# Graph attention: the ELU exponential and layer-norm stage deferred by one group on ScalarE and VectorE, with its own step semaphore, a third peeled trip and a moved empty-row flag

A Trainium2 kernel in raw Bass, reviewed for correctness before it was run.

## The reference

~~~python
import numpy as np
import jax
import jax.numpy as jnp
def _softmax(x, axis=-1):
    return jax.nn.softmax(x, axis=axis)
def _gelu(x):
    return jax.nn.gelu(x, approximate=True)
def _silu(x):
    return jax.nn.silu(x)
def _sigmoid(x):
    return jax.nn.sigmoid(x)
def _layernorm(x, axis=-1, eps=1e-05):
    m = jnp.mean(x, axis=axis, keepdims=True)
    v = jnp.var(x, axis=axis, keepdims=True)
    return (x - m) / jnp.sqrt(v + eps)
def _scatter_add(tgt, idx, src, axis=0):
    return tgt.at[idx].add(src)
def _segment_sum(src, seg, n):
    return jax.ops.segment_sum(src, seg, n)
kernel_name = 'mk_adj_resnorm_d1_adj_r2_bf0363'
def setup_inputs(seed: int=0):
    np.random.seed(seed)
    _w = jnp.asarray
    def _rec_inputs():
        import jax
        import jax.numpy as jnp
        _gk = jax.random.key(seed)
        x = -0.000929 + 1 * jax.random.normal(jax.random.fold_in(_gk, 1), (8192, 128), jnp.float32)
        _a = jax.random.bernoulli(jax.random.fold_in(_gk, 2), 0.000244141, (8192, 8192))
        adj = _a.astype(jnp.int32)
        return (x, adj)
    x, adj = _rec_inputs()
    def _L0_gnn_setup():
        import jax, jax.numpy as jnp
        import numpy as np
        N = 4096
        D_IN = 128
        D_OUT = 128
        ALPHA = 0.2
        NEG = -9000000000000000.0
        key = jax.random.key(seed)
        k1, k2, k3, k4 = jax.random.split(key, 4)
        input = jax.random.normal(k1, (N, D_IN), dtype=jnp.float32)
        adj = jax.random.randint(k2, (N, N), 0, 2, dtype=jnp.int32)
        lim_w = 1.414 * np.sqrt(6.0 / (D_IN + D_OUT))
        W = jax.random.uniform(k3, (D_IN, D_OUT), jnp.float32, -lim_w, lim_w)
        lim_a = 1.414 * np.sqrt(6.0 / (2 * D_OUT + 1))
        a = jax.random.uniform(k4, (2 * D_OUT, 1), jnp.float32, -lim_a, lim_a)
        return {'input': input, 'adj': adj, 'W': W, 'a': a}
    _L0_gnn_all = _L0_gnn_setup()
    _L0_gnn_in = {k: v for k, v in _L0_gnn_all.items() if k in ('W', 'a')}
    del _L0_gnn_all
    return {'x': x, 'adj': adj, 'L0_gnn_W': _L0_gnn_in['W'], 'L0_gnn_a': _L0_gnn_in['a']}
def reference(x, adj, L0_gnn_W, L0_gnn_a):
    import jax
    import jax.numpy as jnp
    def _L0_gnn_ref(input, adj, W, a):
        import jax, jax.numpy as jnp
        import numpy as np
        N = 4096
        D_IN = 128
        D_OUT = 128
        ALPHA = 0.2
        NEG = -9000000000000000.0
        h = input @ W
        a1 = a[:D_OUT, 0]
        a2 = a[D_OUT:, 0]
        e = (h @ a1)[:, None] + (h @ a2)[None, :]
        e = jnp.where(e > 0, e, ALPHA * e)
        e = jnp.where(adj > 0, e, NEG)
        attention = jax.nn.softmax(e, axis=1)
        h_prime = attention @ h
        return jax.nn.elu(h_prime)
    x = _layernorm(x + _L0_gnn_ref(x, adj, L0_gnn_W, L0_gnn_a), axis=-1)
    return x
_drawn_inputs = setup_inputs
def setup_inputs(seed=0):
    import zlib
    import numpy as np
    out = dict(_drawn_inputs(seed))
    spreads = {}
    factors = {}
    for name, (base, spread) in spreads.items():
        noise = np.random.default_rng([zlib.crc32(name.encode()), seed]).standard_normal(out[name].shape)
        drawn = base * np.exp(spread * noise) if base else spread * noise
        out[name] = jnp.asarray(drawn.astype(out[name].dtype))
    for name, factor in factors.items():
        out[name] = (out[name] * factor).astype(out[name].dtype)
    return out
~~~

## The kernel before

This version passed the check below.

Parts that the change does not touch are left out, as marked.

~~~python
from contextlib import ExitStack
import concourse.bass as bass
from concourse import mybir
SLOTS = 10
CHUNKS = 3
NEG = -9000000000000000.0
ALPHA = 0.2
EPS = 1e-5
class Steps:
    def __init__(self, eng, sem):
        self.eng, self.sem, self.n = eng, sem, 0
    def after(self, instruction):
        self.n += 1
        instruction.then_inc(self.sem, 1)
        self.eng.wait_ge(self.sem, self.n)
def hold(eng, sem, value, spare):
    eng.wait_ge(sem, value)
    eng.sem_inc(spare, 1)
def graph_attention(nc, x, adj, W, a, out):
    fp32, i32, u32, bf16 = mybir.dt.float32, mybir.dt.int32, mybir.dt.uint32, mybir.dt.bfloat16
    ACT, ALU, AX = mybir.ActivationFunctionType, mybir.AluOpType, mybir.AxisListType
    N, D = x.shape
    P = 128
    assert D == P and adj.shape[0] == N and adj.shape[1] == N
    TILES = N // P
    EDGES = CHUNKS * P
    HALF = N // 2
    BITS = 8
    FOLD = HALF // BITS
    assert FOLD == 512
    PAIR = 2
    GROUPS = 2
    BODY = PAIR * GROUPS
    BODIES = TILES // BODY
    HALVES = 2 * BODY
    LOAD_SLOTS = 4
    CAND = 2 * 8 * BITS
    PC = PAIR * CHUNKS
    ROW_COL, START_COL = SLOTS, SLOTS + 1
    SENT = SLOTS + 2
# ... lines 41 to 43 left out
    with ExitStack() as stack:
        sb = lambda name, shape, dt: stack.enter_context(nc.sbuf_tensor(name, shape, dt))
        ps = lambda name, shape, dt: stack.enter_context(nc.psum_tensor(name, shape, dt))
        sem = lambda name: stack.enter_context(nc.semaphore(name))
# ... lines 48 to 115 left out
        z = sb("z", [P, PAIR, D], fp32)
        z_neg = sb("z_neg", [P, PAIR, D], fp32)
        z_exp = sb("z_exp", [P, PAIR, D], fp32)
        elu = sb("elu", [P, PAIR, D], fp32)
        y = sb("y", [P, PAIR, D], fp32)
# ... lines 121 to 126 left out
        newton2 = sb("newton2", [P, PAIR], fp32)
        y_out = sb("y_out", [P, GROUPS, PAIR, D], fp32)
        n_bad_f = sb("n_bad_f", [P, 1], fp32)
        n_bad = sb("n_bad", [1, 1], i32)
# ... lines 131 to 171 left out
        loaded = [sem(f"loaded{s}") for s in range(LOAD_SLOTS)]
        gathered = [sem(f"gathered{g}") for g in range(GROUPS)]
        out_stored = [sem(f"out_stored{g}") for g in range(GROUPS)]
        iotas_ready = sem("iotas_ready")
        v_const = sem("v_const")
        consts_ready = sem("consts_ready")
        w_turned = sem("w_turned")
        wt_ready = sem("wt_ready")
        wa_made = sem("wa_made")
        x_summed = sem("x_summed")
        x_mean_ready = sem("x_mean_ready")
        h_mean_made = sem("h_mean_made")
        squared = sem("squared")
        folded = sem("folded")
        picked = sem("picked")
        listed = sem("listed")
        v_front = sem("v_front")
        v_back = sem("v_back")
        starts_made = sem("starts_made")
        routed = sem("routed")
        edges_filled = sem("edges_filled")
        indexed = sem("indexed")
        t_ready = sem("t_ready")
        t_sent = sem("t_sent")
        scored = sem("scored")
        weighed = sem("weighed")
        shared = sem("shared")
        share_sent = sem("share_sent")
        spread_ready = sem("spread_ready")
        summed = sem("summed")
        x_att_ready = sem("x_att_ready")
        h_made = sem("h_made")
        elu_in = sem("elu_in")
        elu_exp = sem("elu_exp")
        out_ready = sem("out_ready")
        bad_counted = sem("bad_counted")
        bad_summed = sem("bad_summed")
        n_bad_ready = sem("n_bad_ready")
        v_rows = sem("v_rows")
        v_row = sem("v_row")
        row_to_pe = sem("row_to_pe")
        pe_to_row = sem("pe_to_row")
        row_picked = sem("row_picked")
        row_loaded = sem("row_loaded")
        row_to_act = sem("row_to_act")
        act_to_row = sem("act_to_row")
        row_done = sem("row_done")
        row_stored = sem("row_stored")
        sp_spare, pool_spare, act_spare, pe_spare, dve_spare = [
            sem(f"{e}_spare") for e in ("sp", "pool", "act", "pe", "dve")]
        def bodies(eng, body):
            body(0, True, False)
            body(1, True, True)
            with eng.Fori(2, BODIES) as i:
                body(i, True, True)
            body(BODIES, False, True)
        first = lambda i: isinstance(i, int) and i == 0
        with nc.Block() as block:
            @block.sync
            def _(sp):
                nc.sync.dma_start(W_sb[:], W).then_inc(weights_loaded, 16)
                with nc.allow_non_contiguous_dma(reason="256 numbers, one per partition"):
                    nc.sync.dma_start(a_sb[:, 0:1], a[D:2 * D, :]).then_inc(weights_loaded, 16)
                    nc.sync.dma_start(a_sb[:, 1:2], a[0:D, :]).then_inc(weights_loaded, 16)
                Q = TILES // 4
                for q in range(4):
                    nc.sync.dma_start(x_sb[:, q * Q:(q + 1) * Q, :],
                                      x_tiles[:, q * Q:(q + 1) * Q, :]).then_inc(x_loaded[q], 16)
                def body(i, front, back):
                    if not front:
                        return
                    for h in range(HALVES):
                        if not (first(i) and h < LOAD_SLOTS):
                            sp.wait_ge(squared, i * HALVES + (h + 1 - LOAD_SLOTS))
                        tile = adj_tiles[bass.ds(i * BODY + h // 2, 1), :, (h % 2) * HALF:(h % 2 + 1) * HALF]
                        nc.sync.dma_start(adj_sb[:, h % LOAD_SLOTS, :], tile.rearrange("o p c -> (o p) c")
                                          ).then_inc(loaded[h % LOAD_SLOTS], 16)
                bodies(sp, body)
                for g in range(GROUPS):
                    sp.wait_ge(out_stored[g], 16 * BODIES)
                sp.wait_ge(n_bad_ready, 1)
                n = sp.value_load(n_bad[0:1, 0:1], min_val=0, max_val=N)
                with sp.If(n > 0):
                    with sp.Fori(0, n) as r:
                        hold(sp, row_picked, r + 1, sp_spare)
                        row = sp.value_load(this_row[0:1, 0:1], min_val=0, max_val=N - 1)
                        nc.sync.dma_start(adj_row[:], adj[bass.ds(row, 1), :].rearrange(
                            "o (c q) -> (o c) q", q=P)).then_inc(row_loaded, 16)
                        nc.sync.dma_start(x_row[:], x[bass.ds(row, 1), :]).then_inc(row_loaded, 16)
                        hold(sp, row_done, r + 1, sp_spare)
                        nc.sync.dma_start(out[bass.ds(row, 1), :], r_out[:]).then_inc(row_stored, 16)
                        hold(sp, row_stored, (r + 1) * 16, sp_spare)
            @block.gpsimd
            def _(pool):
# ... lines 266 to 275 left out
                pool.wait_ge(consts_ready, 1)
                def body(i, front, back):
                    if not front:
                        return
                    for g in range(GROUPS):
                        hold(pool, indexed, i * GROUPS + (g + 1), pool_spare)
                        if not first(i):
                            hold(pool, summed, i * GROUPS + (g + 1 - GROUPS), pool_spare)
                        for c in range(PC):
                            nc.gpsimd.indirect_dma_start(
                                out=nb[:, g, c, :], out_offset=None, in_=x[:, :],
                                in_offset=bass.IndirectOffsetOnAxis(ap=index[:, g, c:c + 1], axis=0),
                                bounds_check=N - 1, oob_is_err=False).then_inc(gathered[g], 16)
                bodies(pool, body)
            @block.scalar
            def _(act):
                act.wait_ge(w_turned, 1)
                nc.scalar.copy(WT_sb[:], misc[:, 0:P]).then_inc(wt_ready, 1)
                def body(i, front, back):
                    def do_square(g, q):
                        h = g * 2 * PAIR + q
                        act.wait_ge(loaded[h % LOAD_SLOTS], i * (16 * HALVES // LOAD_SLOTS)
                                    + 16 * (h // LOAD_SLOTS + 1))
                        if not (first(i) and h < 2):
                            act.wait_ge(folded, i * HALVES + (h - 1))
                        if q == 0 and not first(i):
                            act.wait_ge(listed, i * GROUPS + (g + 1 - GROUPS))
                        nc.scalar.activation(square[:, h % 2, :], adj_sb[:, h % LOAD_SLOTS, :], ACT.Square,
                                             accum_out=half_sum[:, h:h + 1]).then_inc(squared, 1)
                    def store(i_of, g):
                        act.wait_ge(out_ready, i_of * GROUPS + (g + 1))
                        nc.scalar.dma_start(out_tiles[:, bass.ds(i_of * BODY + g * PAIR, PAIR), :],
                                            y_out[:, g, :, :]).then_inc(out_stored[g], 16)
                    for g in range(GROUPS):
                        if front:
                            do_square(g, 0)
                            do_square(g, 1)
                        if back:
                            if g > 0:
                                store(i - 1, g - 1)
                            elif not (isinstance(i, int) and i == 1):
                                store(i - 2, GROUPS - 1)
                            act.wait_ge(scored, (i - 1) * GROUPS + (g + 1))
                            nc.scalar.activation(weight[:], score_e[:], ACT.Exp).then_inc(weighed, 1)
                        if front:
                            do_square(g, 2)
                            do_square(g, 3)
                        if back:
                            act.wait_ge(elu_in, (i - 1) * GROUPS + (g + 1))
                            nc.scalar.activation(z_exp[:], z_neg[:], ACT.Exp).then_inc(elu_exp, 1)
                    if not front:
                        store(i - 1, GROUPS - 1)
                bodies(act, body)
                act.wait_ge(n_bad_ready, 1)
                n = act.value_load(n_bad[0:1, 0:1], min_val=0, max_val=N)
                with act.If(n > 0):
                    with act.Fori(0, n) as r:
                        hold(act, row_to_act, r * 2 + 1, act_spare)
                        nc.scalar.activation(r_w[:], r_e[:], ACT.Exp, bias=r_negmax_bc[:, 0:1],
                                             accum_out=r_wsum[:]).then_inc(act_to_row, 1)
                        hold(act, row_to_act, r * 2 + 2, act_spare)
                        nc.scalar.activation(r_zexp[:], r_zneg[:], ACT.Exp).then_inc(act_to_row, 1)
            @block.tensor
            def _(pe):
                pe.wait_ge(weights_loaded, 48)
                pe.wait_ge(consts_ready, 1)
                nc.tensor.transpose(misc[:, 0:P], W_sb[:], ident[:]).then_inc(w_turned, 1)
                pe.wait_ge(wt_ready, 1)
                for k in range(2):
                    last = nc.tensor.matmul(misc[:, P + k * D:P + (k + 1) * D], a_bc[:, k, :], WT_sb[:],
                                            start=True, stop=True)
                last.then_inc(wa_made, 1)
                for t in range(TILES):
# ... lines 349 to 353 left out
                pe.wait_ge(x_mean_ready, 1)
                nc.tensor.matmul(h_ps[:, 0, 0:D], x_mean_bc[:], W_sb[:], start=True, stop=True
                                 ).then_inc(h_mean_made, 1)
                def body(i, front, back):
                    def do_fold(g, q):
                        h = g * 2 * PAIR + q
                        pe.wait_ge(squared, i * HALVES + (h + 1))
                        if not (first(i) and h < LOAD_SLOTS):
                            pe.wait_ge(picked, i * HALVES + (h + 1 - LOAD_SLOTS))
                        for b in range(BITS):
# ... lines 364 to 366 left out
                        last.then_inc(folded, 1)
                    for g in range(GROUPS):
                        n_front, n_back = i * GROUPS + (g + 1), (i - 1) * GROUPS + (g + 1)
                        if front:
                            do_fold(g, 0)
                        if back:
                            pe.wait_ge(t_ready, n_back)
                            for t in range(PAIR):
# ... lines 375 to 378 left out
                            last.then_inc(t_sent, 1)
                        if front:
                            do_fold(g, 1)
                            do_fold(g, 2)
                        if back:
                            pe.wait_ge(shared, n_back)
                            for c in range(PC):
                                last = nc.tensor.matmul(
                                    share_ps[:, c, :],
                                    row_edge[:, g, c // CHUNKS, (c % CHUNKS) * P:(c % CHUNKS + 1) * P],
                                    share[:, c // CHUNKS, :], start=True, stop=True)
                            last.then_inc(share_sent, 1)
                        if front:
                            do_fold(g, 3)
                        if back:
                            pe.wait_ge(spread_ready, n_back)
                            for t in range(PAIR):
# ... lines 396 to 399 left out
                            last.then_inc(summed, 1)
                        if front:
                            pe.wait_ge(listed, n_front)
                            nc.tensor.matmul(starts_ps, before[:], found[:], start=True, stop=True
                                             ).then_inc(starts_made, 1)
                        if back:
                            pe.wait_ge(x_att_ready, n_back)
                            for t in range(PAIR):
# ... lines 408 to 424 left out
                with pe.If(n > 0):
                    with pe.Fori(0, n) as r:
# ... lines 427 to 448 left out
                        hold(pe, row_to_pe, r * 6 + 6, pe_spare)
                        nc.tensor.matmul(h_ps[0:1, 0, 0:D], r_x[:], W_sb[:], start=True, stop=True
                                         ).then_inc(pe_to_row, 1)
                        hold(pe, row_done, r + 1, pe_spare)
            @block.vector
            def _(dve):
                s = Steps(dve, v_const)
                nc.vector.memset(nb[:], 0.0)
                nc.vector.memset(ones[:], 1.0)
                for b in range(BITS):
                    nc.vector.memset(bit_mask[:, b:b + 1], 1 << b)
                dve.wait_ge(iotas_ready, 7)
                s.after(nc.vector.tensor_scalar(ident[:], offset[:], 0.0, None, ALU.is_equal))
                for b in range(BITS):
                    last = nc.vector.tensor_scalar(bit_ident[:, b, :], ident[:], float(1 << b), None, ALU.mult)
                s.after(last)
                dve.wait_ge(weights_loaded, 48)
                nc.vector.tensor_scalar(before[:], offset[:], 0.0, None, ALU.is_gt)
                nc.vector.tensor_copy(sent[:, :, ROW_COL], row_id[:, 0:1].to_broadcast([P, PAIR]))
                for k in range(2):
                    last = nc.vector.tensor_scalar(a_bc[:, k, :], ones[:], a_sb[:, k:k + 1], None, ALU.mult)
                last.then_inc(consts_ready, 1)
                dve.wait_ge(wa_made, 1)
                nc.vector.tensor_copy(wa_bc[:].rearrange("p k c -> p (k c)"), misc[:, P:3 * P])
                dve.wait_ge(x_summed, 1)
                s.after(nc.vector.tensor_scalar(x_mean[:], x_att_ps[:, 0, 0:1], 1.0 / N, None, ALU.mult))
                nc.vector.tensor_scalar(x_mean_bc[:], ones[:], x_mean[:, 0:1], None, ALU.mult
                                        ).then_inc(x_mean_ready, 1)
                dve.wait_ge(h_mean_made, 1)
                s.after(nc.vector.tensor_copy(h_mean[:], h_ps[:, 0, 0:D]))
                def body(i, front, back):
                    for g in range(GROUPS):
                        if front:
                            dve.sem_clear(v_front)
                        if back:
                            dve.sem_clear(v_back)
                        f, v = Steps(dve, v_front), Steps(dve, v_back)
                        n = (i - 1) * GROUPS + (g + 1)
                        def pick(q):
                            h = g * 2 * PAIR + q
# ... lines 489 to 492 left out
                        def lists():
                            cols = [P, 2 * PAIR * 8, BITS]
                            split = lambda t: t.rearrange("p t (c b) -> p (t c) b", b=BITS)
                            dve.wait_ge(picked, i * HALVES + (g + 1) * 2 * PAIR)
                            f.after(nc.vector.tensor_copy(top_int[:], top_map[:]))
# ... lines 498 to 509 left out
                                f.after(nc.vector.match_replace(cand_rest[:, t, :], code[:, t, 0:8],
                                                                cand[:, t, :], 0.0))
                                last = nc.vector.max(code[:, t, 8:16], cand_rest[:, t, :])
                            f.after(last)
                            nc.vector.tensor_scalar(cap[:, g, :, :], code[:, :, 0:SLOTS], 1e30, NEG,
                                                    ALU.mult, ALU.add)
                            nc.vector.tensor_copy(sent[:, :, 0:SLOTS], code[:, :, 0:SLOTS])
                            nc.vector.tensor_tensor(
                                expected[:], half_sum[:, g * 2 * PAIR:(g + 1) * 2 * PAIR:2],
                                half_sum[:, g * 2 * PAIR + 1:(g + 1) * 2 * PAIR:2], ALU.add)
                            f.after(nc.vector.tensor_scalar(is_code[:], code[:, :, 0:SLOTS], 0.0, None, ALU.is_gt))
                            nc.vector.reduce_sum(found[:], is_code[:], AX.X).then_inc(listed, 1)
                        def route():
                            dve.wait_ge(starts_made, i * GROUPS + (g + 1))
                            nc.vector.tensor_copy(sent[:, :, START_COL], starts_ps)
                            nc.vector.tensor_scalar(empty[:, g, :], found[:], 0.0, None, ALU.is_equal)
                            nc.vector.tensor_tensor(short[:], found[:], expected[:], ALU.not_equal)
                            f.after(nc.vector.tensor_tensor(ends[:], starts_ps, found[:], ALU.add))
                            for t in range(PAIR):
                                last = nc.vector.tensor_scalar(row_edge[:, g, t, :], edge_iota[:],
                                                               sent[:, t, START_COL:START_COL + 1], None, ALU.is_ge)
                            f.after(last)
                            for t in range(PAIR):
                                last = nc.vector.scalar_tensor_tensor(row_edge[:, g, t, :], edge_iota[:],
                                                                      ends[:, t:t + 1], row_edge[:, g, t, :],
                                                                      ALU.is_lt, ALU.mult)
                            last.then_inc(routed, 1)
                            f.after(nc.vector.tensor_scalar(over[:], ends[:], float(EDGES), None, ALU.is_gt))
                            nc.vector.tensor_tensor(bad[:, bass.ds(i * BODY + g * PAIR, PAIR)], short[:],
                                                    over[:], ALU.max)
                        def indices():
                            slots = [P, PC, SLOTS]
                            dve.wait_ge(edges_filled, i * GROUPS + (g + 1))
                            f.after(nc.vector.tensor_copy(edge_in[:], edge_in_ps))
                            f.after(nc.vector.tensor_tensor(slot_of[:], edge_id[:], edge_in[:, :, START_COL],
                                                            ALU.subtract))
                            f.after(nc.vector.tensor_tensor(at_slot[:, g, :, :],
                                                            slot_iota[:].unsqueeze(1).to_broadcast(slots),
                                                            slot_of[:].unsqueeze(2).to_broadcast(slots),
                                                            ALU.is_equal))
                            f.after(nc.vector.tensor_tensor(own_code[:], edge_in[:, :, 0:SLOTS],
                                                            at_slot[:, g, :, :], ALU.mult))
                            f.after(nc.vector.reduce_sum(edge_code[:], own_code[:], AX.X))
                            if not first(i):
                                dve.wait_ge(gathered[g], i * (16 * PC))
                            nc.vector.tensor_scalar(index[:, g, :], edge_code[:], -1.0, float(N),
                                                    ALU.mult, ALU.add).then_inc(indexed, 1)
                            big = [P, PC, P]
                            nc.vector.tensor_tensor(edge_row[:, g, :, :], row_iota[:].unsqueeze(1).to_broadcast(big),
                                                    edge_in[:, :, ROW_COL:ROW_COL + 1].to_broadcast(big),
                                                    ALU.is_equal)
                        def neighbour_scores():
                            mine = bass.ds((i - 1) * BODY + g * PAIR, PAIR)
                            v.after(nc.vector.tensor_tensor(x_wa[:], x_sb[:, mine, :],
                                                            wa_bc[:, 1:2, :].to_broadcast([P, PAIR, D]), ALU.mult))
                            nc.vector.reduce_sum(s_row[:], x_wa[:], AX.X)
                            dve.wait_ge(gathered[g], i * (16 * PC))
                            for c in range(PC):
                                last = nc.vector.tensor_tensor_reduce(
                                    out=dot[:, c, :], in0=nb[:, g, c, :], in1=wa_bc[:, 0, :], scale=1.0, scalar=0.0,
                                    op0=ALU.mult, op1=ALU.add, accum_out=t_edge[:, c:c + 1])
                            v.after(last)
                            nc.vector.tensor_tensor(t_slot[:], at_slot[:, g, :, :],
                                                    t_edge[:].unsqueeze(2).to_broadcast([P, PC, SLOTS]),
                                                    ALU.mult).then_inc(t_ready, 1)
                        def scores():
# ... lines 576 to 582 left out
                            v.after(nc.vector.reduce_max(row_max[:], score_l[:], AX.X))
                            nc.vector.tensor_tensor(score_e[:], score_l[:],
                                                    row_max[:].unsqueeze(2).to_broadcast(slots),
                                                    ALU.subtract).then_inc(scored, 1)
                        def weights():
                            dve.wait_ge(weighed, n)
                            v.after(nc.vector.reduce_sum(w_sum[:], weight[:], AX.X))
                            v.after(nc.vector.reciprocal(w_inv[:], w_sum[:]))
                            nc.vector.tensor_tensor(share[:], weight[:],
                                                    w_inv[:].unsqueeze(2).to_broadcast([P, PAIR, SLOTS]),
                                                    ALU.mult).then_inc(shared, 1)
                        def spread_weights():
                            dve.wait_ge(share_sent, n)
                            v.after(nc.vector.tensor_tensor(own_share[:], share_ps, at_slot[:, g, :, :], ALU.mult))
                            v.after(nc.vector.reduce_sum(edge_w[:], own_share[:], AX.X))
                            nc.vector.tensor_tensor(spread[:], edge_row[:, g, :, :],
                                                    edge_w[:].unsqueeze(2).to_broadcast([P, PC, P]),
                                                    ALU.mult).then_inc(spread_ready, 1)
                        def copy_sums():
                            dve.wait_ge(summed, n)
                            nc.vector.tensor_copy(x_att[:], x_att_ps[:, :, 0:P]).then_inc(x_att_ready, 1)
                        def elu_parts():
                            dve.wait_ge(h_made, n)
                            for t in range(PAIR):
                                last = nc.vector.scalar_tensor_tensor(z[:, t, :], h_mean[:], empty[:, g, t:t + 1],
                                                                      h_ps[:, t, 0:D], ALU.mult, ALU.add)
                            v.after(last)
                            nc.vector.tensor_scalar(z_neg[:], z[:], 0.0, None, ALU.min).then_inc(elu_in, 1)
                        def finish():
                            dve.wait_ge(elu_exp, n)
                            v.after(nc.vector.scalar_tensor_tensor(elu[:], z[:], 0.0, z_exp[:], ALU.max, ALU.add))
                            mine = bass.ds((i - 1) * BODY + g * PAIR, PAIR)
                            v.after(nc.vector.scalar_tensor_tensor(y[:], elu[:], -1.0, x_sb[:, mine, :],
                                                                   ALU.add, ALU.add))
                            norm(v, y, [(y[:, t, :], stats[:, t, :], mean_var[:, t, :]) for t in range(PAIR)],
                                 mean_var[:, :, 1], var_eps[:], guess_i[:], rstd[:], newton[:], newton2[:])
                            if not (isinstance(i, int) and i == 1):
                                dve.wait_ge(out_stored[g], (i - 1) * 16)
                            for t in range(PAIR):
                                last = nc.vector.tensor_scalar(y_out[:, g, t, :], y[:, t, :],
                                                               mean_var[:, t, 0:1], rstd[:, t:t + 1],
                                                               ALU.subtract, ALU.mult)
                            last.then_inc(out_ready, 1)
                        if front:
                            pick(0)
                        if back:
                            neighbour_scores()
                        if front:
                            pick(1)
                        if back:
                            scores()
                        if front:
                            pick(2)
                        if back:
                            weights()
                        if front:
                            pick(3)
                        if back:
                            spread_weights()
                        if front:
                            lists()
                        if back:
                            copy_sums()
                        if front:
                            route()
                        if back:
                            elu_parts()
                        if front:
                            indices()
                        if back:
                            finish()
                def norm(v, y, parts, var, var_e, guess, inv, t1, t2):
                    for part, st, mv in parts:
                        last = nc.vector.bn_stats(st, part)
                    v.after(last)
                    for part, st, mv in parts:
                        last = nc.vector.bn_aggr(mv, st)
                    v.after(last)
                    v.after(nc.vector.tensor_scalar(var_e, var, EPS, None, ALU.add))
                    v.after(nc.vector.tensor_scalar(guess, var_e.bitcast(i32), 1, None, ALU.logical_shift_right))
                    v.after(nc.vector.tensor_scalar(inv.bitcast(i32), guess, -1.0, float(0x5f3759df),
                                                    ALU.mult, ALU.add))
                    for _ in range(3):
                        v.after(nc.vector.tensor_tensor(t1, inv, inv, ALU.mult))
                        v.after(nc.vector.scalar_tensor_tensor(t2, t1, -0.5, var_e, ALU.mult, ALU.mult))
                        v.after(nc.vector.scalar_tensor_tensor(inv, t2, 1.5, inv, ALU.add, ALU.mult))
                bodies(dve, body)
                dve.wait_ge(indexed, BODIES * GROUPS)
                nc.vector.tensor_tensor(key[:], bad[:], row_id[:], ALU.mult)
                nc.vector.reduce_sum(n_bad_f[:], bad[:], AX.X).then_inc(bad_counted, 1)
# ... lines 673 to 675 left out
                n = dve.value_load(n_bad[0:1, 0:1], min_val=0, max_val=N)
                with dve.If(n > 0):
                    product = adj_sb[:, 0:2, :].bitcast(fp32).rearrange("p s (t c) -> p (s t) c", c=D)
                    e = Steps(dve, v_rows)
                    e.after(nc.vector.tensor_tensor(product, x_sb[:], wa_bc[:, 0:1, :].to_broadcast([P, TILES, D]),
                                                    ALU.mult))
                    e.after(nc.vector.reduce_sum(t_all[:], product, AX.X))
                    with dve.Fori(0, n) as r:
                        dve.sem_clear(v_row)
                        v = Steps(dve, v_row)
                        nc.vector.reduce_max(key_max[:], key[:], AX.X).then_inc(row_to_pe, 1)
                        hold(dve, pe_to_row, r * 8 + 1, dve_spare)
                        v.after(nc.vector.reduce_max(this_key[:], misc[0:1, 0:P], AX.X))
                        nc.vector.tensor_scalar(this_row[:], this_key[:], -1.0, None, ALU.add).then_inc(row_picked, 1)
                        hold(dve, pe_to_row, r * 8 + 2, dve_spare)
                        v.after(nc.vector.tensor_copy(key_bc[:], misc[:, P:P + 1]))
# ... lines 692 to 695 left out
                        nc.vector.reduce_sum(r_s[:], x_dot[:], AX.X).then_inc(row_to_pe, 1)
                        nc.vector.tensor_scalar(mask[:], adj_row[:], 0.0, None, ALU.is_gt).then_inc(row_to_pe, 1)
                        hold(dve, pe_to_row, r * 8 + 3, dve_spare)
                        v.after(nc.vector.tensor_copy(s_bc[:], misc[:, P + 1:P + 2]))
                        v.after(nc.vector.tensor_scalar(r_score[:], t_all[:], s_bc[:, 0:1], None, ALU.add))
                        nc.vector.scalar_tensor_tensor(r_lrelu[:], r_score[:], ALPHA, r_score[:], ALU.mult, ALU.max)
                        hold(dve, pe_to_row, r * 8 + 4, dve_spare)
# ... lines 703 to 707 left out
                        hold(dve, pe_to_row, r * 8 + 5, dve_spare)
                        nc.vector.tensor_reduce(r_negmax[:], misc[0:1, 0:P], AX.X, ALU.max, negate=True
                                                ).then_inc(row_to_pe, 1)
                        hold(dve, pe_to_row, r * 8 + 6, dve_spare)
# ... lines 712 to 715 left out
                        hold(dve, pe_to_row, r * 8 + 8, dve_spare)
                        v.after(nc.vector.tensor_scalar(r_z[:], h_ps[0:1, 0, 0:D], r_inv[:, 0:1], None, ALU.mult))
                        nc.vector.tensor_scalar(r_zneg[:], r_z[:], 0.0, None, ALU.min).then_inc(row_to_act, 1)
                        hold(dve, act_to_row, r * 2 + 2, dve_spare)
                        v.after(nc.vector.scalar_tensor_tensor(r_elu[:], r_z[:], 0.0, r_zexp[:], ALU.max, ALU.add))
# ... lines 721 to 727 left out
_INS = ['x', 'adj', 'L0_gnn_W', 'L0_gnn_a']
_OUTS = [((8192, 128), 'float32')]
def kernel(**inputs):
    import numpy as _np
    import concourse.bacc as _bacc
    from concourse import mybir as _mybir
# ... lines 734 to 736 left out
    for name in _INS:
        a = _np.ascontiguousarray(inputs[name])
        arrays[f"in_{name}"] = a
        args.append(nc.dram_tensor(f"in_{name}", a.shape, _mybir.dt.from_np(a.dtype), kind="ExternalInput").ap())
    for i, (shape, dtype) in enumerate(_OUTS):
        dt = _mybir.dt.from_np(_np.dtype(dtype))
        args.append(nc.dram_tensor(f"out_{i}", shape, dt, kind="ExternalOutput").ap())
# ... lines 744 to 747 left out
~~~

## The change

The change takes the tail of each group (ELU, residual, layer norm) out of its own slot and runs it inside the next group's slot, so that VectorE need not stall on ScalarE's exponential soon after `elu_parts`. ScalarE issues the delayed `exp_elu` between squares and stores the previous group's rows at the end of the slot. `finish` takes explicit coordinates `(j, g)` and counts its steps on `v_finish`. Body 2 is peeled because its first delayed group still belongs to body 0, and `empty` is now written after the older group has used it.

~~~diff
--- before.py
+++ after.py
@@ -186,8 +186,9 @@
         picked = sem("picked")
         listed = sem("listed")
         v_front = sem("v_front")
         v_back = sem("v_back")
+        v_finish = sem("v_finish")
         starts_made = sem("starts_made")
         routed = sem("routed")
         edges_filled = sem("edges_filled")
         indexed = sem("indexed")
@@ -221,12 +222,15 @@
             sem(f"{e}_spare") for e in ("sp", "pool", "act", "pe", "dve")]
         def bodies(eng, body):
             body(0, True, False)
             body(1, True, True)
-            with eng.Fori(2, BODIES) as i:
+            body(2, True, True)
+            with eng.Fori(3, BODIES) as i:
                 body(i, True, True)
             body(BODIES, False, True)
-        first = lambda i: isinstance(i, int) and i == 0
+        at = lambda i, number: isinstance(i, int) and i == number
+        first = lambda i: at(i, 0)
+        before_back = lambda i, g: (i - 1, g - 1) if g else (i - 2, GROUPS - 1)
         with nc.Block() as block:
             @block.sync
             def _(sp):
                 nc.sync.dma_start(W_sb[:], W).then_inc(weights_loaded, 16)
@@ -305,26 +309,31 @@
                     def store(i_of, g):
                         act.wait_ge(out_ready, i_of * GROUPS + (g + 1))
                         nc.scalar.dma_start(out_tiles[:, bass.ds(i_of * BODY + g * PAIR, PAIR), :],
                                             y_out[:, g, :, :]).then_inc(out_stored[g], 16)
+                    def exp_weights(g):
+                        act.wait_ge(scored, (i - 1) * GROUPS + (g + 1))
+                        nc.scalar.activation(weight[:], score_e[:], ACT.Exp).then_inc(weighed, 1)
+                    def exp_elu(j, g):
+                        act.wait_ge(elu_in, j * GROUPS + (g + 1))
+                        nc.scalar.activation(z_exp[:], z_neg[:], ACT.Exp).then_inc(elu_exp, 1)
                     for g in range(GROUPS):
+                        prev = back and not (at(i, 1) and g == 0)
                         if front:
                             do_square(g, 0)
                             do_square(g, 1)
-                        if back:
-                            if g > 0:
-                                store(i - 1, g - 1)
-                            elif not (isinstance(i, int) and i == 1):
-                                store(i - 2, GROUPS - 1)
-                            act.wait_ge(scored, (i - 1) * GROUPS + (g + 1))
-                            nc.scalar.activation(weight[:], score_e[:], ACT.Exp).then_inc(weighed, 1)
+                        if prev:
+                            exp_elu(*before_back(i, g))
                         if front:
                             do_square(g, 2)
+                        if back:
+                            exp_weights(g)
+                        if front:
                             do_square(g, 3)
-                        if back:
-                            act.wait_ge(elu_in, (i - 1) * GROUPS + (g + 1))
-                            nc.scalar.activation(z_exp[:], z_neg[:], ACT.Exp).then_inc(elu_exp, 1)
+                        if prev:
+                            store(*before_back(i, g))
                     if not front:
+                        exp_elu(i - 1, GROUPS - 1)
                         store(i - 1, GROUPS - 1)
                 bodies(act, body)
                 act.wait_ge(n_bad_ready, 1)
                 n = act.value_load(n_bad[0:1, 0:1], min_val=0, max_val=N)
@@ -521,9 +530,8 @@
                             nc.vector.reduce_sum(found[:], is_code[:], AX.X).then_inc(listed, 1)
                         def route():
                             dve.wait_ge(starts_made, i * GROUPS + (g + 1))
                             nc.vector.tensor_copy(sent[:, :, START_COL], starts_ps)
-                            nc.vector.tensor_scalar(empty[:, g, :], found[:], 0.0, None, ALU.is_equal)
                             nc.vector.tensor_tensor(short[:], found[:], expected[:], ALU.not_equal)
                             f.after(nc.vector.tensor_tensor(ends[:], starts_ps, found[:], ALU.add))
                             for t in range(PAIR):
                                 last = nc.vector.tensor_scalar(row_edge[:, g, t, :], edge_iota[:],
@@ -553,8 +561,9 @@
                             if not first(i):
                                 dve.wait_ge(gathered[g], i * (16 * PC))
                             nc.vector.tensor_scalar(index[:, g, :], edge_code[:], -1.0, float(N),
                                                     ALU.mult, ALU.add).then_inc(indexed, 1)
+                            nc.vector.tensor_scalar(empty[:, g, :], found[:], 0.0, None, ALU.is_equal)
                             big = [P, PC, P]
                             nc.vector.tensor_tensor(edge_row[:, g, :, :], row_iota[:].unsqueeze(1).to_broadcast(big),
                                                     edge_in[:, :, ROW_COL:ROW_COL + 1].to_broadcast(big),
                                                     ALU.is_equal)
@@ -607,18 +616,20 @@
                                 last = nc.vector.scalar_tensor_tensor(z[:, t, :], h_mean[:], empty[:, g, t:t + 1],
                                                                       h_ps[:, t, 0:D], ALU.mult, ALU.add)
                             v.after(last)
                             nc.vector.tensor_scalar(z_neg[:], z[:], 0.0, None, ALU.min).then_inc(elu_in, 1)
-                        def finish():
-                            dve.wait_ge(elu_exp, n)
+                        def finish(j, g):
+                            dve.sem_clear(v_finish)
+                            v = Steps(dve, v_finish)
+                            dve.wait_ge(elu_exp, j * GROUPS + (g + 1))
                             v.after(nc.vector.scalar_tensor_tensor(elu[:], z[:], 0.0, z_exp[:], ALU.max, ALU.add))
-                            mine = bass.ds((i - 1) * BODY + g * PAIR, PAIR)
+                            mine = bass.ds(j * BODY + g * PAIR, PAIR)
                             v.after(nc.vector.scalar_tensor_tensor(y[:], elu[:], -1.0, x_sb[:, mine, :],
                                                                    ALU.add, ALU.add))
                             norm(v, y, [(y[:, t, :], stats[:, t, :], mean_var[:, t, :]) for t in range(PAIR)],
                                  mean_var[:, :, 1], var_eps[:], guess_i[:], rstd[:], newton[:], newton2[:])
-                            if not (isinstance(i, int) and i == 1):
-                                dve.wait_ge(out_stored[g], (i - 1) * 16)
+                            if not first(j):
+                                dve.wait_ge(out_stored[g], j * 16)
                             for t in range(PAIR):
                                 last = nc.vector.tensor_scalar(y_out[:, g, t, :], y[:, t, :],
                                                                mean_var[:, t, 0:1], rstd[:, t:t + 1],
                                                                ALU.subtract, ALU.mult)
@@ -630,8 +641,10 @@
                         if front:
                             pick(1)
                         if back:
                             scores()
+                            if not (at(i, 1) and g == 0):
+                                finish(*before_back(i, g))
                         if front:
                             pick(2)
                         if back:
                             weights()
@@ -648,10 +661,10 @@
                         if back:
                             elu_parts()
                         if front:
                             indices()
-                        if back:
-                            finish()
+                        if not front and g == GROUPS - 1:
+                            finish(i - 1, g)
                 def norm(v, y, parts, var, var_e, guess, inv, t1, t2):
                     for part, st, mv in parts:
                         last = nc.vector.bn_stats(st, part)
                     v.after(last)
~~~

## The check

The check is the build for the chip, then a run in the instruction-level simulator with its race detector on. The run must end, and the outputs must be finite and agree with the reference within bounds. The ways it can end:

A. it passes
B. a data race: two accesses to the same memory (SBUF, PSUM or DRAM) that nothing orders, a PSUM bank conflict among them
C. a semaphore race: a wait that different increments can meet, or an increment or clear that is not ordered with a wait and can change what the wait sees
D. deadlock or hang: instructions wait on each other for ever, whether the build finds the cycle, the simulator stops, or the run times out
E. NaN or inf turns up in an output or on the way
F. wrong values: finite, but they differ from the reference by more than the check allows
G. a read of memory that was never written or still holds another tile's data, or an access out of bounds
H. the build refuses the kernel: no space, an operand or instruction that the hardware rules do not allow, or a check of the builder such as low-precision accumulation
I. the chip stops the program with an error

## The review, before the run

**Indices of the delayed group.** Slot (i, g) has back tile (i-1, g). `before_back` gives (i-1, 0) for g=1 and (i-2, 1) for g=0, which is the previous back tile. Both engines skip only i=1, g=0. Body 1 g=1 handles (0,0), body 2 g=0 handles (0,1), and the loop starts at i=3 with j=1. In body 16, ScalarE and VectorE handle (14,1), then (15,0), then (15,1) through the `not front` tail. That makes 32 each of `elu_in`, `elu_exp`, `out_ready` and stores. `out_stored[g]` ends at 256, which SP's `16 * BODIES` expects.

**z, z_neg, z_exp (one buffer each).** This is the riskiest reuse, because the data now lives across a slot.
- `elu_parts(n)` overwrites `z` and `z_neg`. `finish(n-1)` comes earlier in the same slot, after `scores()`.
- `finish(n-1)` waits on `elu_exp`, so ScalarE has read `z_neg`. It also waits for its own read of `z` and `z_exp` through `v.after`.
- ScalarE writes `z_exp(n)` only after `elu_in(n)`, which VectorE raises after that read.

Nothing between writes these tensors. Safe.

**y_out and the store.** `finish(j, g)` waits `out_stored[g] >= 16*j`, which is exactly stores 0..j-1 of that half. It skips the wait only for the Python integer j=0; body 2 is peeled so that (0,1) takes that path. Store j is issued only after that wait, so one DMA per semaphore is in flight. Safe.

**y, stats, rstd, newton.** Only VectorE uses them, once per slot (twice in the last). The last read of `y` raises `out_ready` without a local wait. Before the next `finish`, `weights`, `spread_weights` and `elu_parts` all contain completed waits, even in body 16. Safe.

**v_finish.** It is cleared at the head of `finish`. Every earlier increment was matched by a `wait_ge` on VectorE. `v_back` keeps its own count through `weights` and `spread_weights`. The existing clear of `v_front` soon after `indices` has the same shape as in body 0 of the old version.

**empty.** The old order wrote `empty[:, g, :]` for body i in `route` before `elu_parts` read it for body i-1. The write now sits in `indices`, after `elu_parts` has waited for its reads. The next read is one body later, with many waits between. The Trainium skill's VectorE page warns that a same-engine read after a write needs a wait, and those waits supply it. `found` still holds (i, g) there: `lists` wrote it, `starts_made` ordered it, and the next `lists` is a slot away. The flag is now correct; the numeric effect is a small `h_mean` term.

**Deadlock.** In slot (i, g):
- ScalarE reaches `exp_elu(prev)` after squares 0 and 1. Square 1 needs folds only through the previous group's last, and `elu_in(prev)` was raised in the previous slot. So `finish(prev)` is released without anything later on VectorE.
- Square 2 needs fold 0 of this slot, which PE does first.
- `exp_weights` needs `scored`, raised before `finish`. Square 3 needs fold 1, after `t_ready`, also raised before `finish`.
- Fold 3 needs `shared` and square 3; `weights` precedes `pick(3)`.
- The store needs `finish(prev)`, which does not depend on it.

No cycle.

**PSUM.** PE's program is unchanged. `h_ps` is rewritten only after `x_att_ready(n)`, which follows the completed reads of `elu_parts(n-1)`. `finish` touched no PSUM.

**Build.** One more semaphore fits within the 256 on the core, of which some are reserved. Register expressions with `i - 2` already existed in ScalarE's store; the new `x_sb` slice starts at 6 at the lowest.

The place deserving least trust is the delayed `finish` in slot (i, 0), with single-buffered `z` and register-valued j; the waits above close it.

Chances: A 89%, B 3%, C 2%, D 2%, E 0.5%, F 2%, G 0.5%, H 0.8%, I 0.2%.
Forecast: A

## The result

The version passed the check.

## Which parts matter

Each of these was run through the same check:

- the change without its part at lines 313 to 525 (from `if back:`) of the kernel before: passed the check

## Why

**One group late, with nothing lost.** With 64 tiles and `BODY = 4`, `BODIES` is 16. ScalarE and VectorE both map a slot through `before_back` and both skip only body 1, group 0. The last group has no later slot, so body 16 adds `exp_elu(i - 1, GROUPS - 1)` on ScalarE and `finish(i - 1, g)` on VectorE. That gives 32 increments each of `elu_in`, `elu_exp` and `out_ready`. Each `out_stored[g]` reaches 256, which is SP's `16 * BODIES`. Without the extra `exp_elu`, `elu_exp` would stop at 31 and the last `finish` would wait for ever (not run).

**The single copies of `z`, `z_neg` and `z_exp`.** They now live across a slot boundary.
- In each slot that has it, `finish(*before_back(i, g))` stands after `scores()` and ahead of `elu_parts()`, which overwrites `z` and `z_neg`.
- `dve.wait_ge(elu_exp, j * GROUPS + (g + 1))` shows that ScalarE has read `z_neg`, and the first `v.after` in `finish` closes the reads of `z` and `z_exp`.
- ScalarE writes `z_exp` again only after the next `elu_in`.

With `finish` placed after `elu_parts()`, the new group's `z` would replace the old one before its use (not run).

**Step counting.** `finish` runs in the middle of the `v_back` chain, between `scores()` and `weights()`. It clears and counts `v_finish` only. Clearing and counting `v_back` there would leave the semaphore at the 16 steps of `finish`, whatever the outer `Steps` count had reached, so the waits in `weights()` would no longer stand for their own instructions (not run).

**`y_out`.** `dve.wait_ge(out_stored[g], j * 16)` asks for stores 0 to j-1 of that half, and store j is issued only after `out_ready`. The peeled body 2 turns `finish(0, 1)` into a Python case without that wait. With a register the wait would have been for 0, so the peel does not look needed for the counts (not run).

**No cycle.** On ScalarE `exp_elu(prev)` follows squares 0 and 1 and needs an `elu_in` from the previous slot. On VectorE `finish` comes before `pick(2)`, and the `exp_elu` it waits for comes before squares 2 and 3, so it needs neither of them. `exp_weights(g)` needs `scored`, raised before `finish`. The store waits for `out_ready`, and `finish` does not wait for that store.

**What the run with a part left out decides.** Leaving out lines 313 to 525 restores the old ScalarE order and the early `empty` write in `route()`, while VectorE still defers `finish` and still writes `empty` in `indices()` as well. It passed.
- The new ScalarE order is therefore not needed to pass. In the old order the exponential ends the slot of its own group, and the store waits for a `finish` that depends on nothing after that store.
- The removal of the early `empty` write is not needed to pass either. With it, `route()` for body i overwrites `empty[:, g, :]` before `elu_parts()` reads it for body i-1. The kernel before had that order and passed too.

Reading the code, the early write gives the wrong body's flag. A row is empty with a chance of about e^-2, or 13.5 %, so about 23 % of the rows of bodies 0 to 14 would get a wrong flag (body 16 has no `route()`, so body 15 keeps its own). The term is `h_mean`, whose entries are about sqrt(128) × 0.125 × 0.011 ≈ 0.016, beside normalised outputs of order 1. That the bounds accept this is inferred from the two passes.

**Not settled.** No run isolates the `z` ordering, `v_finish` or the peel. Whether any row took the `n_bad` path is not shown.

## On a chip

No chip run is shown, so whether the deferral saves VectorE time is open. The simulator pass also does not settle what the shifted overlap does on silicon; from the code, `finish` touches no PSUM, and its dependent steps are waited on as the Trainium skill's VectorE page requires of same-engine reads after writes.

## The review in hindsight

The forecast of A was right. The deciding step was to follow the single-buffered tensors across the slot: "`elu_parts(n)` overwrites `z` and `z_neg`. `finish(n-1)` comes earlier in the same slot, after `scores()`." The group mapping with its 32 counts, and the slot-by-slot deadlock trace, closed the other two serious risks.

It also saw that the old order fed `elu_parts` the wrong body's `empty` flag and called the effect "a small `h_mean` term". It put no number on that term. The input distributions in the reference give about 0.016 per entry on about 22 % of all rows. The kernel before had passed with that order, so the check's silence about `empty` could be read off before any run.

The review treated the new ScalarE order as something to prove safe, which it did. It did not ask whether the old order would also have worked. The run with lines 313 to 525 left out passed the check with the old order.

## What to carry to other kernels

When a stage is deferred by one trip, list every single-buffered tensor it reads and check that the late reader comes before the next writer in code order, with a completed wait on each engine involved. Then count the first skipped trip and the extra last trip on every engine that takes part. A step counter that is cleared inside another counted chain needs its own semaphore if the outer chain goes on with its old count. A passing check does not prove that a small term is right: here versions with the early flag write and the one with only the late write all passed, so size such a term by hand.
